# A change to a kernel

A Trainium2 kernel in raw Bass. Each change is traced through the code before it is run; then its result is given, and at the end why.

## The inputs

From the reference program:

~~~python
kernel_name = 'mk_adaln_d1_jaxref_r4_f00bca'
_drawn_inputs = setup_inputs
def setup_inputs(seed: int=0):
    np.random.seed(seed)
    _w = jnp.asarray
    def _L0_attn_setup():
        import jax, jax.numpy as jnp
        import numpy as np
        EPS = 1e-08
        def _combine(c1, c2):
            a1, b1 = c1
            a2, b2 = c2
            return (a1 * a2, a2 * b1 + b2)
        key = jax.random.key(seed)
        ks = jax.random.split(key, 5)
        B, S, D = (4, 512, 256)
        H = 2 * D
        x = jax.random.normal(ks[0], (B, S, D), dtype=jnp.float32)
        rms_scale = jnp.ones((D,), dtype=jnp.float32)
        split_scale = jax.random.uniform(ks[1], (D,), dtype=jnp.float32)
        W_K = jax.random.normal(ks[2], (D, H), dtype=jnp.float32) * D ** (-0.5)
        W_ugg = jax.random.normal(ks[3], (D, 3 * H), dtype=jnp.float32) * D ** (-0.5)
        W_out = jax.random.normal(ks[4], (H, D), dtype=jnp.float32) * H ** (-0.5)
        return {'x': x, 'rms_scale': rms_scale, 'split_scale': split_scale, 'W_K': W_K, 'W_ugg': W_ugg, 'W_out': W_out}
    _L0_attn_in = _L0_attn_setup()
    def _L0_ffn_setup():
        import jax, jax.numpy as jnp
        import numpy as np
        N_EMBED = 256
        FFN_HIDDEN = 1024
        NUM_EXPERTS = 8
        TOP_K = 2
        key = jax.random.key(seed)
        ks = jax.random.split(key, 8)
        d, f, E = (N_EMBED, FFN_HIDDEN, NUM_EXPERTS)
        s_d = 1.0 / np.sqrt(d)
        s_f = 1.0 / np.sqrt(f)
        return {'x': jax.random.normal(ks[0], (2, 512, d), dtype=jnp.float32), 'Wg': jax.random.uniform(ks[1], (d, E), jnp.float32, -s_d, s_d), 'bg': jax.random.uniform(ks[2], (E,), jnp.float32, -s_d, s_d), 'W1': jax.random.uniform(ks[3], (E, d, f), jnp.float32, -s_d, s_d), 'b1': jax.random.uniform(ks[4], (E, f), jnp.float32, -s_d, s_d), 'W2': jax.random.uniform(ks[5], (E, f, d), jnp.float32, -s_f, s_f), 'b2': jax.random.uniform(ks[6], (E, d), jnp.float32, -s_f, s_f)}
    _L0_ffn_in = _L0_ffn_setup()
    _L0_c = _w((lambda *s: np.random.randn(*s).astype(np.float32) * 0.05)(4, 256))
    _L0_wmod = _w((lambda *s: np.random.randn(*s).astype(np.float32) * 0.05)(256, 6 * 256) * 256 ** (-0.5))
    _d = {'L0_attn_x': _L0_attn_in['x'], 'L0_attn_rms_scale': _L0_attn_in['rms_scale'], 'L0_attn_split_scale': _L0_attn_in['split_scale'], 'L0_attn_W_K': _L0_attn_in['W_K'], 'L0_attn_W_ugg': _L0_attn_in['W_ugg'], 'L0_attn_W_out': _L0_attn_in['W_out'], 'L0_ffn_Wg': _L0_ffn_in['Wg'], 'L0_ffn_bg': _L0_ffn_in['bg'], 'L0_ffn_W1': _L0_ffn_in['W1'], 'L0_ffn_b1': _L0_ffn_in['b1'], 'L0_ffn_W2': _L0_ffn_in['W2'], 'L0_ffn_b2': _L0_ffn_in['b2'], 'L0_c': _L0_c, 'L0_wmod': _L0_wmod}
    _x0 = _d['L0_attn_x']
    _d['L0_attn_x'] = jax.random.normal(jax.random.fold_in(jax.random.key(seed), 1), (4, 1024, 256), dtype=_x0.dtype)
    del _x0
    return _d
def setup_inputs(seed=0):
    import zlib
    import numpy as np
    out = dict(_drawn_inputs(seed))
    spreads = {'L0_attn_rms_scale': (1.0, 0.6)}
    factors = {'L0_attn_split_scale': 4.433,
     'L0_attn_W_K': 8.0,
     'L0_ffn_bg': 8.0,
     'L0_ffn_b1': 25.42,
     'L0_ffn_b2': 8.0}
    for name, (base, spread) in spreads.items():
        noise = np.random.default_rng([zlib.crc32(name.encode()), seed]).standard_normal(out[name].shape)
        drawn = base * np.exp(spread * noise) if base else spread * noise
        out[name] = jnp.asarray(drawn.astype(out[name].dtype))
    for name, factor in factors.items():
        out[name] = (out[name] * factor).astype(out[name].dtype)
    return out
~~~

## The kernel

This version passes the check below. Parts that the changes do not touch are left out, as marked.

~~~python
from contextlib import ExitStack
import concourse.bass as bass
from concourse import mybir
F32 = mybir.dt.float32
F32R = mybir.dt.float32r
BF16 = mybir.dt.bfloat16
I32 = mybir.dt.int32
ALU = mybir.AluOpType
ACT = mybir.ActivationFunctionType
AX = mybir.AxisListType.X
D = 256
H = 512
# ... lines 13 to 20 left out
NB = 4
TOK = NG * T
CAP = TOK
MAGIC = 0x5F3759DF
NE0, NE = 5, 8
SPARE = E * CAP + E * 256
SENT = 16 * 8
# ... lines 28 to 37 stand in the diff
    "x2_summed", "x2_mean", "x2_squared", "x2_stats", "x2_scaled", "x2_scaled_last", "h2_ready", "h2_ready_last", "h2_turned", "h2t_copied", "logits_done",
    "chosen", "ranked", "ranks_read", "places_ready", "sent0", "sent4", "sent5", "sent6", "counted", "first_bound", "second_bound",
    "total_counted", "counts_ready", "gate_diff", "gate_sigmoid", "weights_ready", "pad_places", "pads_sent0",
    "pads_sent1", "few_ready", "pads_done", "meta_made", "meta_copied", "gb_loaded", "tick_pool", "tick_sp",
    "raw_loaded0", "raw_loaded1", "split_high1", "split_high2", "split_low1", "split_low2", "rows_loaded",
    "rows_turned", "rows_high", "rows_low", "layer1_done", "gelu_done", "hidden_low", "layer2_done", "y_taken",
    "y_ready", "y_sent0", "y_sent1", "dve_a", "dve_b", "dve_c", "dve_d", "act_own", "pool_own",
)
def build(nc, x, rms, split, W_K, W_ugg, W_out, Wg, bg, W1, b1, W2, b2, c, wmod, out):
# ... lines 47 to 53 left out
    with ExitStack() as ctx:
        def sb(stack, name, shape, dt=F32):
            return stack.enter_context(nc.sbuf_tensor(name, shape, dt))
# ... lines 57 to 60 left out
        ident = sb(ctx, "ident", [128, 128])
# ... lines 62 to 66 left out
        sv = sb(ctx, "sv", [128, 2])
# ... lines 68 to 78 left out
        rin = sb(ctx, "rin", [128, 2, 4])
# ... lines 80 to 109 left out
        tp = [ctx.enter_context(nc.psum_tensor(f"tp{i}", [128, 512], F32)) for i in range(2)]
        mm = [ctx.enter_context(nc.psum_tensor(f"mm{i}", [128, 512], F32)) for i in range(4)]
# ... lines 112 to 120 left out
        xb, hb = [None] * 3, [None] * 4
        xh, xl, wog = [None, None], [None, None], [None, None]
        SH, SL = [None, None], [None, None]
        with ExitStack() as gone:
            sqj = sb(gone, "sqj", [128, 4, D])
            wo = sb(gone, "wo", [128, 4, D])
            wog[0] = sb(gone, "wog0", [128, 4, D])
            xb[2] = sb(gone, "xb2", [128, 4, D])
            hb[0] = sb(gone, "hb0", [128, 4, D])
            hb[1] = sb(gone, "hb1", [128, 4, D])
            xb[0] = sb(gone, "xb0", [128, 4, D])
            xnb = sb(gone, "xnb", [128, 4, D])
            xh[0] = sb(gone, "xh0", [128, 2, T], F32R)
            xl[0] = sb(gone, "xl0", [128, 2, T], F32R)
# ... lines 135 to 140 left out
        with ExitStack() as mixing:
            WH = sb(mixing, "WH", [128, 2, 2048], F32R)
            WL = sb(mixing, "WL", [128, 2, 2048], F32R)
            xh[1] = sb(mixing, "xh1", [128, 2, T], F32R)
            xl[1] = sb(mixing, "xl1", [128, 2, T], F32R)
            xb[1] = sb(mixing, "xb1", [128, 4, D])
            hb[2] = sb(mixing, "hb2", [128, 4, D])
# ... lines 148 to 151 left out
            hb[3] = sb(mixing, "hb3", [128, 4, D])
# ... lines 153 to 169 left out
        wat = wraw[0].rearrange("p (c n) -> p c n", c=2)
# ... lines 171 to 177 left out
        rowsT = tp[0][:, :].rearrange("p (k t) -> p k t", k=2)
        dump = iof[:, 180:196].rearrange("p (j e) -> p j e", j=2)
        S = {name: ctx.enter_context(nc.semaphore("s_" + name)) for name in SEMAPHORES}
        own = {"dve_a": 0, "dve_b": 0, "dve_c": 0, "act_own": 0, "pool_own": 0}
# ... lines 182 to 184 left out
        def bc(ap, j):
            return ap.unsqueeze(1).to_broadcast([128, j, ap.shape[-1]])
        def link(e, ins, name):
            own[name] += 1
            ins.then_inc(S[name], 1)
            e.wait_ge(S[name], own[name])
        def lk(e, ins, name):
            own[name] += 1
            n = own[name]
            ins.then_inc(S[name], 1)
            yield
            e.wait_ge(S[name], n)
        def weave(*chains):
            live = list(chains)
            while live:
                for chain in list(live):
                    if next(chain, "done") == "done":
                        live.remove(chain)
        def some(n, *chains):
            for _ in range(n):
                for chain in chains:
# ... lines 206 to 213 stand in the diff
            return routing(g)[:, 0:4 * E]
        def at_places(g):
            return routing(g)[:, 128:128 + 4 * E]
        def at_base(g):
            return routing(g)[:, 160:160 + E]
        def at_totals():
            return tp[1][:, 256:256 + E]
        def early(i):
            return 0 if i < NE0 else 1
        def split_high(e, n, q):
            r = slice(q * 512, (q + 1) * 512)
# ... lines 225 to 229 left out
            else:
                e.activation(SH[n % 2][:, r], wraw[n % 2][:, r], ACT.Copy).then_inc(done, 1)
        def split_low(e, n, q):
            r = slice(q * 512, (q + 1) * 512)
            e.wait_ge(S["split_high1" if q < 4 else "split_high2"], 4 * n + q % 4 + 1)
            e.tensor_tensor(SL[n % 2][:, r], wraw[n % 2][:, r], SH[n % 2][:, r].bitcast(F32), ALU.subtract)\
# ... lines 236 to 244 left out
        def count_of(e, rs, n):
            k, half = (e.alloc_register(f"{name}{n}") for name in ("tiles", "half"))
            e.reg_alu(half, rs[n // (E // 2)], 5 * (n % (E // 2)), ALU.logical_shift_right)
            e.reg_alu(k, half, 1, ALU.logical_shift_right)
            e.reg_alu(k, k, 15, ALU.bitwise_and)
            e.reg_alu(half, half, 1, ALU.bitwise_and)
            return e.snap(k, min_val=1, max_val=CAP // TE - 1), half
        def more_tiles(e, rs, n, tile):
            k, half = count_of(e, rs, n)
            with e.Fori(0, k):
                tile(False, 2)
            with e.If_ne(half, 0):
# ... lines 257 to 287 left out
        def sp_program(e):
# ... lines 289 to 296 left out
            e.dma_start(xb[0][:, :, :], rows(x_rows, 0)).then_inc(S["x_loaded0"], 16)
            e.dma_start(vrow[0:64, :], b1.rearrange("e (f p) -> (e f) p", p=128)).then_inc(S["vec_loaded"], 16)
            e.dma_start(vrow[64:66, :], rms.rearrange("(c p) -> c p", p=128)).then_inc(S["vec_loaded"], 16)
            e.dma_start(vrow[66:68, :], split.rearrange("(c p) -> c p", p=128)).then_inc(S["vec_loaded"], 16)
            e.dma_start(vrow[68:76, :], c.rearrange("b (c p) -> (b c) p", p=128)).then_inc(S["vec_loaded"], 16)
            e.dma_start(wmod_sb[:, :, 0:512], wmod[:, 0:512].rearrange("(c p) n -> p c n", p=128))\
                .then_inc(S["wmod_loaded"], 16)
# ... lines 304 to 314 stand in the diff
            e.wait_ge(S["mod_written"], 16)
            e.dma_start(mb[:, 0, 2 * D:6 * D], modd[0, 2 * D:6 * D].partition_broadcast(128))\
                .then_inc(S["mod_loaded0"], 16)
            for b in range(1, 3):
                e.dma_start(mb[:, b, :], modd[b, :].partition_broadcast(128)).then_inc(S[f"mod_loaded{b}"], 16)
            e.wait_ge(S["zero_made"], 1)
            for n in range(E):
                e.dma_start(Xd[n * CAP:n * CAP + 128, :], zfill).then_inc(S["pads_zeroed"], 16)
            e.dma_start(Xd[SPARE:SPARE + 128, 0:D], zfill[:, 0:D]).then_inc(S["pads_zeroed"], 16)
            e.wait_ge(S["meta_made"], 4)
# ... lines 325 to 331 stand in the diff
                e.wait_ge(S["x2_ready"], g + 1)
                e.dma_start(rows(out_rows, g), x2b[:, g % 2, :, :]).then_inc(S[f"x2_stored{g % 2}"], 16)
            for g in range(NG):
                if g == 3:
                    e.wait_ge(S["h2_ready"], 2)
                    e.dma_start(mb[:, 0, :], modd[3, :].partition_broadcast(128)).then_inc(S["mod_loaded0"], 16)
                if g + 3 < NG:
# ... lines 339 to 376 left out
            e.wait_ge(S["main_done"], 16 * (NG - 1))
# ... lines 378 to 436 left out
        def pool_program(e):
            e.memset(ident[:, :], 0.0).then_inc(S["const_made"], 1)
# ... lines 439 to 442 left out
            e.affine_select(out=ident[:, :], in_=ident[:, :], compare_op=ALU.not_equal, fill=1.0, base=0,
# ... lines 444 to 469 left out
            e.wait_ge(S["vec_copied"], 1)
            e.tensor_tensor(sv[:, :], vT[:, 64:66], vT[:, 66:68], ALU.mult).then_inc(S["scale_made"], 1)
# ... lines 472 to 486 left out
            def ln1_modulate(g):
                b = g // 2
                if b == 0:
                    e.wait_ge(S["mod0_copied"], 2)
                else:
                    e.wait_ge(S[f"mod_loaded{b % 3}"], 16 * (b // 3 + 1))
                e.wait_ge(S["x_scaled"], g + 1)
                hg = hb[g % 4][:, :, :]
                link(e, e.tensor_tensor(hg, hg, bc(mod(b, 1), 4), ALU.mult), "pool_own")
                if g >= 2:
                    beside(g - 2, 2)
                e.tensor_tensor(hg, hg, bc(mod(b, 0), 4), ALU.add).then_inc(S["h_ready"], 1)
            def gate_wout(b):
                e.wait_ge(S["wout_loaded"], 16)
                e.wait_ge(S[f"mod_loaded{b % 3}"], 16 * (b // 3 + 1))
                past(e, "projected", 8 * (b - 1))
                e.tensor_tensor(wog[b % 2][:, :, :], wo[:, :, :], bc(mod(b, 2), 4), ALU.mult)\
                    .then_inc(S["wout_gated"], 1)
            def gate_h(g):
# ... lines 506 to 511 stand in the diff
                e.tensor_tensor(hg, hg, xb[g % 3][:, :, :], ALU.add).then_inc(S["hx_ready"], 1)
            def ln2_modulate(g):
                b = g // 2
                e.wait_ge(S["x2_scaled"], g + 1)
                hv = h2all[:, 4 * g:4 * g + 4, 0:D]
                link(e, e.tensor_tensor(hv, hv, bc(mod(b, 4), 4), ALU.mult), "pool_own")
                if g + 1 < NG - 1:
                    beside(g + 1, 3)
                e.tensor_tensor(hv, hv, bc(mod(b, 3), 4), ALU.add).then_inc(S["h2_ready"], 1)
            def ln2_modulate_half(half):
                g = NG - 1
                b = g // 2
                e.wait_ge(S["x2_scaled_last"], half + 1)
                for j in range(4 * g + 2 * half, 4 * g + 2 * half + 2):
                    hv = h2all[:, j, 0:D]
                    link(e, e.tensor_tensor(hv, hv, mod(b, 4), ALU.mult), "pool_own")
                    i = e.tensor_tensor(hv, hv, mod(b, 3), ALU.add)
                i.then_inc(S["h2_ready_last"], 1)
            def send(g, half):
                for n in range(4 * half, 4 * half + 4):
# ... lines 532 to 588 left out
            e.wait_ge(S["main_done"], 16 * (NG - 1))
# ... lines 590 to 642 left out
                    else:
                        grow("y_sent0", 16)
                if n:
                    tile(True, 2)
                more_tiles(e, ks, n, tile)
            due("gb_loaded", 32)
            due("y_sent0")
# ... lines 650 to 660 stand in the diff
            def ln1_scale(g):
                e.wait_ge(S["x_stats"], g + 1)
                past(e, "x2_ready", g - 3)
# ... lines 664 to 675 stand in the diff
                e.wait_ge(S["rms_ready"], g + 1)
                past(e, "xn_turned", 2 * g)
                for j in range(4):
                    i = e.activation(xnb[:, j, :], hb[g % 4][:, j, :], ACT.Copy, scale=rin[:, g % 2, j:j + 1])
                i.then_inc(S["xn_ready"], 1)
            def xn_high(g):
                for k in range(2):
                    e.wait_ge(S["xn_turned"], 2 * g + k + 1)
                    past(e, "main_done", 16 * (g - 1))
                    e.activation(xh[g % 2][:, k, :], tp[k][:, :], ACT.Copy).then_inc(S["xn_high"], 1)
            def gates_in(g, hc):
# ... lines 687 to 689 left out
                link(e, e.activation(kb[:, hc, 0:1], kb[:, hc, T:T + 1] if g % 2 else zcol[:, :], ACT.Copy), "act_own")
                e.wait_ge(S["main_done"], 4 * n + 1)
                e.activation(kb[:, hc, 1:T + 1], mm[0][:, :], ACT.Sigmoid).then_inc(S["k_ready"], 1)
                e.wait_ge(S["main_done"], 4 * n + 2)
                past(e, "u_gated", n - 1)
                e.activation(sgi[:, n % 2, :], mm[1][:, :], ACT.Sigmoid).then_inc(S["in_gated"], 1)
            def gate_out(g, hc):
                n = 4 * g + hc
                e.wait_ge(S["main_done"], 4 * n + 4)
                e.activation(mm[3][:, :], mm[3][:, :], ACT.Sigmoid).then_inc(S["out_gated"], 1)
# ... lines 700 to 707 left out
            def ln2_scale(g):
                e.wait_ge(S["x2_stats"], g + 1)
                e.wait_ge(S["pads_zeroed"], 16 * (E + 2))
                for j in range(4):
                    scale, bias = (rsn2[:, g % 2, q, j:j + 1] for q in range(2))
                    i = e.activation(h2all[:, 4 * g + j, 0:D], x2b[:, g % 2, j, :], ACT.Identity, scale=scale, bias=bias)
                i.then_inc(S["x2_scaled"], 1)
            def ln2_scale_half(half):
                g = NG - 1
                e.wait_ge(S["x2_stats"], NG)
                for j in range(2 * half, 2 * half + 2):
                    scale, bias = (rsn2[:, g % 2, q, j:j + 1] for q in range(2))
                    i = e.activation(h2all[:, 4 * g + j, 0:D], x2b[:, g % 2, j, :], ACT.Identity, scale=scale, bias=bias)
                i.then_inc(S["x2_scaled_last"], 1)
                if half:
                    e.sem_inc(S["x2_scaled"], 1)
            def h2t_copy(g):
                past(e, "logits_done", g)
                for k in range(2):
                    e.wait_ge(S["h2_turned"], 2 * g + k + 1)
                    e.activation(h2T[:, k, :], tp[k][:, :], ACT.Copy).then_inc(S["h2t_copied"], 1)
            def h2t_copy_half(g, half):
                past(e, "logits_done", g)
                e.wait_ge(S["h2_turned"], 2 * g + half + 1)
                e.activation(h2T[:, :, half * 256:(half + 1) * 256], tp[1][:, :].rearrange("p (k t) -> p k t", k=2), ACT.Copy)\
                    .then_inc(S["h2t_copied"], 1)
            def gate_sigmoid(g):
# ... lines 735 to 738 left out
                else:
                    e.activation(sgw[:, :, :], exw[:, :, :], ACT.Tanh, scale=0.5).then_inc(S["gate_sigmoid"], 1)
            def high_rows():
                due("rows_turned", 1)
                e.activation(fh[:, :, :], rowsT, ACT.Copy).then_inc(S["rows_high"], 1)
            e.wait_ge(S["const_made"], 4)
            e.activation(gl[:, :], zcol[:, :], ACT.Sigmoid)
            e.wait_ge(S["vec_turned"], 1)
            e.activation(vT[:, :], tp[0][:, 0:76], ACT.Copy).then_inc(S["vec_copied"], 1)
# ... lines 748 to 763 stand in the diff
                    h2t_copy(g - 2)
                gate_out(g, 0)
                if g == NG - 1:
                    e.wait_ge(S["projected"], 4 * (NG - 2))
                    e.wait_ge(S["hx_ready"], NG - 1)
                    for q in range(4, 8):
                        split_high(e, 0, q)
# ... lines 771 to 776 left out
                if g == 0:
                    ln1_square(1)
                elif g + 1 < NG:
                    ln1_xn(g + 1)
# ... lines 781 to 790 left out
                if g == 0:
                    ln1_xn(1)
# ... lines 793 to 796 left out
                if g + 1 < NG:
                    xn_high(g + 1)
# ... lines 799 to 801 left out
                if g + 2 < NG:
                    ln1_square(g + 2)
# ... lines 804 to 807 left out
            def gelu(n, f, parts):
                c_ = slice(0, 128 * parts)
# ... lines 810 to 812 left out
                e.activation(hh[:, f, c_], mm[f % 4][:, c_], ACT.Gelu_apprx_tanh, bias=bias)
                e.activation(mm[f % 4][:, c_], mm[f % 4][:, c_], ACT.Gelu_apprx_tanh, bias=bias)\
# ... lines 815 to 851 left out
            for n in range(E):
                def tile(first, parts):
                    for f in range(NF):
                        gelu(n, f, parts)
                        if first and n + 1 < E and f >= 4:
                            split_high(e, n + 1, f)
                    high_rows()
                if n:
                    tile(True, 2)
# ... lines 861 to 874 stand in the diff
                    for k in range(2):
                        for t, (a, b) in enumerate(((WH, xh), (WH, xl), (WL, xh))):
                            i = e.matmul(mm[q][:, :], a[:, k, c0:c0 + 128], b[g % 2][:, k, :],
                                         start=(k == 0 and t == 0), stop=(k == 1 and t == 2))
                    i.then_inc(S["main_done"], 1)
            def main(g, hc):
                main_part(g, hc, 0)
                main_part(g, hc, 1)
            def turn_xn(g):
                e.wait_ge(S["xn_ready"], g + 1)
                e.wait_ge(S["vec_copied"], 1)
                past(e, "xn_low", 2 * g)
                past(e, "ranks_read", g - 2)
                for k in range(2):
                    for j in range(4):
                        i = e.transpose(tp[k][:, j * 128:(j + 1) * 128], xnb[:, j, k * 128:(k + 1) * 128], ident[:, :])
                    i.then_inc(S["xn_turned"], 1)
            def project(g, hc):
# ... lines 893 to 897 left out
                for j in range(4):
                    i = e.matmul(yb[j // 2][:, (j % 2) * D:(j % 2 + 1) * D], og[:, n % 2, j * 128:(j + 1) * 128],
                                 wog[(g // 2) % 2][:, hc, :], start=(hc == 0 and j % 2 == 0), stop=(hc == 3),
                                 skip_group_check=True)
                i.then_inc(S["projected"], 1)
            def turn_h2(g):
                e.wait_ge(S["h2_ready"], g + 1)
                e.wait_ge(S["xn_low"], 2 * min(g + 3, NG))
                past(e, "ranks_read", g)
                for k in range(2):
                    for j in range(4):
                        i = e.transpose(tp[k][:, j * 128:(j + 1) * 128],
                                        h2all[:, 4 * g + j, k * 128:(k + 1) * 128], ident[:, :])
                    i.then_inc(S["h2_turned"], 1)
            def turn_h2_half(g, half):
                if g == NG - 1:
                    e.wait_ge(S["h2_ready_last"], half + 1)
# ... lines 915 to 917 left out
                e.wait_ge(S["h2t_copied"], 2 * g + half)
                for k in range(2):
                    for j in range(2):
                        i = e.transpose(tp[1][:, k * 256 + j * 128:k * 256 + (j + 1) * 128],
                                        h2all[:, 4 * g + 2 * half + j, k * 128:(k + 1) * 128], ident[:, :])
# ... lines 923 to 932 left out
            def rank(g):
# ... lines 934 to 938 left out
                e.matmul(o, upper[:, :], flat, start=True, stop=False, skip_group_check=True)
                for q in range(1, 4):
                    e.matmul(o[:, E * q:4 * E], ones[:, :], flat[:, 0:E * (4 - q)], start=False, stop=False,
                             skip_group_check=True)
                i = e.matmul(o, ones[:, :], bc(csum[:, :], 4), start=False, stop=True, skip_group_check=True)
                if g in (NG - 3, NG - 2):
                    i = e.matmul(at_base(g), ones[:, :], csum[:, :], start=True, stop=True, skip_group_check=True)
                if g == NG - 1:
                    for j in range(4):
                        e.matmul(at_totals(), ones[:, :], selb[:, j, :], start=(j == 0), stop=False, skip_group_check=True)
                    i = e.matmul(at_totals(), ones[:, :], csum[:, :], start=False, stop=True, skip_group_check=True)
                i.then_inc(S["ranked"], 1)
            def turn():
                due("rows_loaded", 32)
                for k in range(2):
                    for j in range(2):
                        i = e.transpose(rowsT[:, k, j * 128:(j + 1) * 128], xin[:, j, k * 128:(k + 1) * 128], ident[:, :])
                i.then_inc(S["rows_turned"], 1)
            def layer1(n, f):
# ... lines 958 to 960 left out
                for k in range(2):
                    for t, (a, b) in enumerate(((w1h, fh), (w1h, fl), (w1l, fh))):
                        i = e.matmul(mm[f % 4][:, 0:TE], a[:, k, f * 128:(f + 1) * 128], b[:, k, :],
                                     start=(k == 0 and t == 0), stop=(k == 1 and t == 2))
                i.then_inc(S["layer1_done"], 1)
            def layer2(n, f, parts):
# ... lines 967 to 969 left out
                for j in range(parts):
                    for t, (a, b) in enumerate(((hh, w2h), (hh, w2l), (hl, w2h))):
                        i = e.matmul(yb[0][:, j * D:(j + 1) * D], a[:, f, j * 128:(j + 1) * 128], b[:, f, :],
                                     start=(f == 0 and j == 0 and t == 0), stop=(f == NF - 1 and t == 2),
                                     skip_group_check=True)
# ... lines 975 to 977 left out
            e.transpose(tp[0][:, 0:76], vrow[:, :], ident[0:76, 0:76]).then_inc(S["vec_turned"], 1)
            e.wait_ge(S["c_silu"], 1)
            e.wait_ge(S["wmod_loaded"], 16)
            for to, c0 in ((mm[3], D), (yb[0], 0)):
                for k in range(2):
                    i = e.matmul(to[:, 0:D], scT[:, k, 0:1].to_broadcast([128, 128]), wmod_sb[:, k, c0:c0 + D],
                                 start=(k == 0), stop=(k == 1))
                i.then_inc(S["mod_made"], 1)
            for n in range(3):
                if n == 1:
                    e.wait_ge(S["wmod2_loaded"], 16)
                for k in range(2):
# ... lines 990 to 996 stand in the diff
                if g >= 2:
                    turn_h2(g - 2)
                main_part(g, 0, 1)
                if g >= 1:
                    project(g - 1, 3)
                if g >= 2:
                    logits(g - 2)
# ... lines 1004 to 1013 left out
                else:
                    turn_xn(g + 1)
# ... lines 1016 to 1022 left out
            for i in range(NE):
# ... lines 1024 to 1027 left out
                for f in range(NF):
                    if i == 0 and f < 4:
                        emptied, _ = KINDS[f]
# ... lines 1031 to 1080 left out
        def dve_program(e):
            due, grow, to_registers = counter(e, "dve", ("gelu_done", "rows_high", "layer2_done", "y_taken", "y_sent0", "y_sent1",
                                                         "rows_loaded", "gb_loaded", "dve_d"))
            def rsqrt(v, y, a):
                yield from lk(e, e.tensor_scalar(a.bitcast(I32), v.bitcast(I32), 1, None, ALU.logical_shift_right), "dve_a")
                yield from lk(e, e.tensor_scalar(y.bitcast(I32), a.bitcast(I32), -1, MAGIC, ALU.mult, ALU.add), "dve_a")
                for _ in range(3):
                    yield from lk(e, e.tensor_tensor(a, y, y, ALU.mult), "dve_a")
                    yield from lk(e, e.scalar_tensor_tensor(a, a, -0.5, v, ALU.mult, ALU.mult), "dve_a")
                    yield from lk(e, e.scalar_tensor_tensor(y, a, 1.5, y, ALU.add, ALU.mult), "dve_a")
            def moments(src, q, y, free, free_n, ready):
                for j in range(4):
                    i = e.bn_stats(bst[:, q, j, :], src[:, j, :])
                yield from lk(e, i, "dve_a")
                for j in range(4):
                    i = e.bn_aggr(mv[:, q, j, :], bst[:, q, j, :])
                yield from lk(e, i, "dve_a")
                v, a = nt[:, 2 * q, :], nt[:, 2 * q + 1, :]
                yield from lk(e, e.tensor_scalar(v, mv[:, q, :, 1], 1e-5, None, ALU.add), "dve_a")
# ... lines 1100 to 1103 left out
            def ln1_stats(g):
                e.wait_ge(S[X_LOADED[g % 3]], 16 * (g // 3 + 1))
                yield from moments(xb[g % 3][:, :, :], 0, rsn[:, g % 2, :, :], "x_scaled", g - 1, "x_stats")
            def ln1_norm(g):
                e.wait_ge(S["h_squared"], g + 1)
                v, y, a, d = (nt[:, q, :] for q in range(4, 8))
                yield from lk(e, e.tensor_scalar(v, ss[:, g % 2, :], 1.0 / D, 1e-34, ALU.mult, ALU.max), "dve_a")
                yield from rsqrt(v, y, a)
                yield from lk(e, e.tensor_tensor(d, v, y, ALU.mult), "dve_a")
# ... lines 1113 to 1123 stand in the diff
                    yield from lk(e, e.scalar_tensor_tensor(t, m, -1.0, m, ALU.mult, ALU.max), name)
                    yield from lk(e, e.tensor_scalar(m, m, 0.0, 2.0, ALU.is_ge, ALU.mult), name)
                    yield from lk(e, e.tensor_scalar(t, t, 0.25, None, ALU.max), name)
                    yield from lk(e, e.scalar_tensor_tensor(m, m, -1.0, t, ALU.add, ALU.mult), name)
                e.wait_ge(S["mod_copied"], 3)
                for n in (1, 4):
                    m = modr[:, n * D:(n + 1) * D]
                    e.tensor_scalar(m, m, 1.0, None, ALU.add)
                weave(guard(2, mtmp[:, 0, :], "dve_a"), guard(5, mtmp[:, 1, :], "dve_b"))
                e.sem_inc(S["mod_guarded"], 1)
            def xn_low(g):
                for k in range(2):
                    e.wait_ge(S["xn_high"], 2 * g + k + 1)
                    e.tensor_tensor(xl[g % 2][:, k, :], tp[k][:, :], xh[g % 2][:, k, :].bitcast(F32), ALU.subtract)\
                        .then_inc(S["xn_low"], 1)
            def low_rows():
                due("rows_high", 1)
                e.tensor_tensor(fl[:, :, :], rowsT, fh[:, :, :].bitcast(F32), ALU.subtract).then_inc(S["rows_low"], 1)
# ... lines 1142 to 1144 left out
            def recur(g, hc):
                n = 4 * g + hc
                e.wait_ge(S["in_gated"], n + 1)
                e.wait_ge(S["main_done"], 4 * n + 3)
                e.tensor_tensor(mm[2][:, :], mm[2][:, :], sgi[:, n % 2, :], ALU.mult).then_inc(S["u_gated"], 1)
                e.wait_ge(S["k_ready"], n + 1)
                e.wait_ge(S["u_gated"], n + 1)
                e.scalar_tensor_tensor(mm[2][:, :], kb[:, hc, 1:T + 1], 1.0, mm[2][:, :], ALU.subtract, ALU.mult)\
                    .then_inc(S["w_ready"], 1)
                e.wait_ge(S["w_ready"], n + 1)
                e.tensor_tensor_scan(ob[:, :], kb[:, hc, 0:T], mm[2][:, :], cy[:, hc:hc + 1] if g % 2 else 0.0,
# ... lines 1156 to 1159 left out
                e.tensor_tensor(og[:, n % 2, :], ob[:, :], mm[3][:, :], ALU.mult).then_inc(S["o_gated"], 1)
                if g % 2 == 0:
                    link(e, e.tensor_copy(cy[:, hc:hc + 1], ob[:, T - 1:T]), "dve_a")
            def add_y(g):
# ... lines 1164 to 1169 left out
                for j in range(4):
                    i = e.scalar_tensor_tensor(x2b[:, g % 2, j, :], hb[g % 4][:, j, :], 1.0,
                                               yb[j // 2][:, (j % 2) * D:(j % 2 + 1) * D], ALU.mult, ALU.subtract,
# ... lines 1173 to 1176 left out
            def ln2_stats(g):
# ... lines 1178 to 1180 left out
                yield from lk(e, e.tensor_scalar(v, sm2[:, 2, :], 1.0 / D, 1e-5, ALU.mult, ALU.add), "dve_a")
# ... lines 1182 to 1184 left out
            def top2(g):
# ... lines 1186 to 1195 left out
                yield from lk(e, e.tensor_tensor(Lg[:, :, :], at_logits(g).rearrange("p (j e) -> p j e", j=4),
                                                 bc(bgb[:, :], 4), ALU.add), "dve_b")
# ... lines 1198 to 1205 left out
                e.tensor_tensor(exw[:, :, 0:E], Lg[:, :, :], wide(m1), ALU.subtract)
                yield
                e.tensor_tensor(exw[:, :, E], m2, m1, ALU.subtract).then_inc(S["gate_diff"], 1)
# ... lines 1209 to 1263 left out
            def pads_go(n0, n1):
                t, x_, v = (prex[:, q, :, n0:n1] for q in range(1, 4))
                dmp = dump[:, :, n0:n1]
                link(e, e.tensor_tensor(t, x_, dmp, ALU.subtract), "dve_a")
                link(e, e.tensor_tensor(t, t, v, ALU.mult), "dve_a")
                link(e, e.tensor_tensor(t, t, dmp, ALU.add), "dve_a")
                e.tensor_scalar(prei[:, :, n0:n1], t, float(DW // MW), float(D // MW), ALU.mult, ALU.add)\
                    .then_inc(S["pad_places"], 1)
            def pads():
                x_, v = prex[:, 2, :, :], prex[:, 3, :, :]
                link(e, e.tensor_tensor(x_, rt[:, 2, 0:2, :], tq.unsqueeze(2).to_broadcast([128, 2, E]), ALU.subtract),
                     "dve_a")
                link(e, e.tensor_tensor(v, x_, ebase[:, 0:2, :], ALU.is_ge), "dve_a")
                link(e, e.scalar_tensor_tensor(v, selb[:, 0:2, :], 0.5, v, ALU.is_lt, ALU.mult), "dve_a")
                pads_go(0, 1)
            def pads_where():
                a, x_, v = (prex[:, q, :, :] for q in (0, 2, 3))
                link(e, e.tensor_tensor(a, ebase[:, 0:2, :], bc(nf[:, 0, :], 2), ALU.add), "dve_a")
                link(e, e.tensor_tensor(a, x_, a, ALU.is_ge), "dve_a")
                link(e, e.tensor_tensor(v, v, a, ALU.mult), "dve_a")
                pads_go(1, E)
            def counts():
                yield from lk(e, e.tensor_scalar(nf[:, 1, :], nf[:, 0, :], -128.0, None, ALU.add), "dve_a")
                e.tensor_scalar(nmint[:, :], nf[:, 1, :], 0.0, None, ALU.max).then_inc(S["counts_ready"], 1)
                yield
                yield from lk(e, e.tensor_reduce(kf3[:, 2:3], nf[:, 1, :], AX, ALU.min), "dve_a")
                e.tensor_scalar(few[:, :], kf3[:, 2:3], 0.0, None, ALU.is_lt).then_inc(S["few_ready"], 1)
                yield
            def tile_counts():
                e.tensor_scalar(less[:, 0:1], bounds[:, 5:6], float(TE), None, ALU.subtract)
                yield
                yield from lk(e, e.tensor_scalar(less[:, 1:2], bounds[:, 9:10], float(CAP), None, ALU.subtract), "dve_a")
                yield from lk(e, e.tensor_tensor(nf[:, :, 0:2], nf[:, :, 0:2], bc(less[:, :], 2), ALU.subtract), "dve_a")
                yield from lk(e, e.tensor_tensor(ncmp[:, :, :, :], nf[:, :, :].unsqueeze(3).to_broadcast([128, 2, E, 14]),
                                                 thr.unsqueeze(1).to_broadcast([128, 2, E, 14]), ALU.is_gt), "dve_a")
                yield from lk(e, e.tensor_reduce(kf2[:, :, :], ncmp[:, :, :, :], AX, ALU.add), "dve_a")
                yield from lk(e, e.scalar_tensor_tensor(kf2[:, 0, :], kf2[:, 0, :], 2.0, kf2[:, 1, :], ALU.add, ALU.add), "dve_a")
                yield from lk(e, e.tensor_tensor(kf2[:, 0, :], kf2[:, 0, :], iof[:, 196:204], ALU.mult), "dve_a")
                yield from lk(e, e.tensor_reduce(kf3[:, 0:2], kf2[:, 0, :].rearrange("p (h i) -> p h i", h=2), AX, ALU.add), "dve_a")
                e.tensor_copy(kpk[:, :], kf3[:, 0:2]).then_inc(S["counts_ready"], 1)
                yield
# ... lines 1305 to 1322 stand in the diff
                    weave(ln1_stats(1))
                elif g + 2 < NG:
                    weave(ln1_stats(g + 2), ln1_norm(g + 1))
                elif g + 1 < NG:
                    weave(ln1_norm(g + 1))
                else:
                    e.wait_ge(S["x2_ready"], NG - 2)
# ... lines 1330 to 1343 left out
                if g + 1 < NG:
                    xn_low(g + 1)
                else:
                    e.wait_ge(S["xn_turned"], 2 * NG)
# ... lines 1348 to 1356 left out
            def hidden(f, parts):
                w_ = slice(0, 128 * parts)
                due("gelu_done", 1)
                e.tensor_tensor(hl[:, f, w_], mm[f % 4][:, w_], hh[:, f, w_].bitcast(F32), ALU.subtract)\
# ... lines 1361 to 1376 left out
            def result(b2row, parts, fresh):
                due("layer2_done", NF)
                e.tensor_tensor(ytmp[:, 0:parts, :], yb[0][:, 0:parts * D].rearrange("p (j d) -> p j d", j=parts),
                                bc(b2row, parts), ALU.add).then_inc(S["y_taken"], 1)
# ... lines 1381 to 1392 left out
            e.wait_ge(S["main_done"], 16 * NG)
# ... lines 1394 to 1397 left out
            for i in range(NE):
# ... lines 1399 to 1402 left out
                for f in range(NF):
# ... lines 1404 to 1408 left out
                    if i == 0 and f in (3, 4):
                        some(3, choice)
                    if i == 0 and f >= 5:
                        some(2, choice, spread)
                    if i == 1 and f == 0:
                        weave(spread)
                    if i == 1 and f >= 2:
                        some(2, places)
                        some(1, shares)
# ... lines 1418 to 1421 left out
                    if i == 2 and f >= 3:
                        some(3, second)
                    if i == 3 and f in range(1, 7):
                        some(2, last_places)
                        some(1, last_shares)
# ... lines 1427 to 1432 left out
                    if i == 5 and f < 5:
                        some(2, loops)
# ... lines 1435 to 1440 left out
                if i == 0:
                    weave(choice)
                    some(4, spread)
# ... lines 1444 to 1504 left out
~~~

## The check

Each version is built for the chip and then run in the instruction-level simulator with its race detector on. The run must end, and the outputs must be finite and agree with the reference within bounds. A version can fail by a data race, a semaphore race, a deadlock, NaN or inf, wrong values, a read of memory that it has not written, or a refusal by the build. The simulator fills memory that was never written with NaN and refuses most reads of bytes that still belong to an earlier tile.

## Change 1, to the kernel above

~~~diff
--- before.py
+++ after.py
@@ -28,10 +28,11 @@
 KINDS = (("k_ready", 0), ("in_gated", 2), ("scanned", 1), ("o_gated", 3))
 X_LOADED = ("x_loaded0", "x_loaded1", "x_loaded2")
 SEMAPHORES = (
-    "x_loaded0", "x_loaded1", "x_loaded2", "wk_loaded", "wugg_loaded", "wout_loaded", "wmod_loaded", "wmod2_loaded",
+    "x_loaded0", "x_loaded1", "x_loaded2", "wk_loaded", "wugg_loaded1", "wugg_loaded2", "wugg_loaded3", "wout_loaded", "wmod_loaded", "wmod2_loaded",
     "vec_loaded", "gate_loaded", "b2_loaded0", "b2_loaded1", "const_made", "iota_made", "vec_turned", "vec_copied", "c_sigmoid",
     "c_silu", "scale_made", "mod_made", "mod0_copied", "mod_copied", "mod_guarded", "mod_written", "mod_loaded0",
     "mod_loaded1", "mod_loaded2", "zero_made", "pads_zeroed", "w_high", "w_low", "wout_gated",
+    "x_first_scaled", "h_first", "xn_first_ready", "xn_first_turned", "xn_first_high", "xn_first_low",
     "x_stats", "x_scaled", "h_ready", "h_squared", "rms_ready", "xn_ready", "xn_turned", "xn_high", "xn_low",
     "hx_ready", "main_done", "in_gated", "k_ready", "out_gated", "u_gated", "w_ready", "scanned",
     "o_gated", "projected", "x2_ready", "x2_stored0", "x2_stored1",
@@ -206,8 +207,8 @@
                     next(chain, None)
         def mod(b, n):
             return mb[:, b % 3, n * D:(n + 1) * D]
-        def kinds_of(part):
-            return slice(0, H) if part == 0 else slice(H, 4 * H)
+        def kind_of(q):
+            return slice(KINDS[q][1] * H, (KINDS[q][1] + 1) * H)
         def routing(g):
             return tp[0 if g < NG - 2 else 1]
         def at_logits(g):
@@ -304,11 +305,14 @@
             e.dma_start(wat[:, :, 0:H], W_K.rearrange("(c p) n -> p c n", p=128)).then_inc(S["wk_loaded"], 16)
             e.dma_start(wmod_sb[:, :, 512:1536], wmod[:, 512:1536].rearrange("(c p) n -> p c n", p=128))\
                 .then_inc(S["wmod2_loaded"], 16)
-            e.dma_start(wat[:, :, H:4 * H], W_ugg.rearrange("(c p) n -> p c n", p=128)).then_inc(S["wugg_loaded"], 16)
-            e.dma_start(wo[:, :, :], W_out.rearrange("(c p) n -> p c n", p=128)).then_inc(S["wout_loaded"], 16)
+            for q in range(1, 4):
+                c0 = (KINDS[q][1] - 1) * H
+                e.dma_start(wat[:, :, kind_of(q)], W_ugg[:, c0:c0 + H].rearrange("(c p) n -> p c n", p=128))\
+                    .then_inc(S[f"wugg_loaded{q}"], 16)
             e.dma_start(wg[:, :, :], Wg.rearrange("(c p) n -> p c n", p=128)).then_inc(S["gate_loaded"], 16)
             e.dma_start(bgb[:, :], bg.partition_broadcast(128)).then_inc(S["gate_loaded"], 16)
             e.dma_start(xb[1][:, :, :], rows(x_rows, 1)).then_inc(S["x_loaded1"], 16)
+            e.dma_start(wo[:, :, :], W_out.rearrange("(c p) n -> p c n", p=128)).then_inc(S["wout_loaded"], 16)
             e.dma_start(xb[2][:, :, :], rows(x_rows, 2)).then_inc(S["x_loaded2"], 16)
             e.wait_ge(S["mod_guarded"], 1)
             e.dma_start(modd, modr).then_inc(S["mod_written"], 16)
@@ -325,7 +329,7 @@
             e.dma_start(Xd[SPARE:SPARE + 128, D:DW], prem[:, 0, :]).then_inc(S["pads_zeroed"], 16)
             e.dma_start(b2e[:, :], b2[0:1, :].rearrange("e d -> (e d)").partition_broadcast(128))\
                 .then_inc(S["b2_loaded0"], 16)
-            e.wait_ge(S["w_low"], 4)
+            e.wait_ge(S["w_low"], 8)
             load_w1(0)
             load_w2(0)
             def store_x2(g):
@@ -506,6 +510,8 @@
                 b = g // 2
                 e.wait_ge(S[f"mod_loaded{b % 3}"], 16 * (b // 3 + 1))
                 e.wait_ge(S["xn_ready"], g + 1)
+                if g == 0:
+                    e.wait_ge(S["xn_first_ready"], 1)
                 e.wait_ge(S[X_LOADED[g % 3]], 16 * (g // 3 + 1))
                 hg = hb[g % 4][:, :, :]
                 link(e, e.tensor_tensor(hg, hg, bc(mod(b, 2), 4), ALU.mult), "pool_own")
@@ -650,11 +656,12 @@
             due("y_sent1")
         def act_program(e):
             due, grow, to_registers = counter(e, "act", ("layer1_done", "layer2_done", "rows_turned"))
-            def weights_high(part, k):
-                cols = kinds_of(part)
-                e.wait_ge(S[("wk_loaded", "wugg_loaded")[part]], 16)
+            def weights_high(q):
+                cols = kind_of(q)
+                e.wait_ge(S[f"wugg_loaded{q}" if q else "wk_loaded"], 16)
                 e.wait_ge(S["scale_made"], 1)
-                e.activation(WH[:, k, cols], wat[:, k, cols], ACT.Copy, scale=sv[:, k:k + 1]).then_inc(S["w_high"], 1)
+                for k in range(2):
+                    e.activation(WH[:, k, cols], wat[:, k, cols], ACT.Copy, scale=sv[:, k:k + 1]).then_inc(S["w_high"], 1)
             def mod_rows(n):
                 e.wait_ge(S["mod_made"], n + 3)
                 e.activation(modr[:, n * 512:(n + 1) * 512], mm[n][0:NB, :], ACT.Copy).then_inc(S["mod_copied"], 1)
@@ -664,12 +671,16 @@
                 for j in range(4):
                     i = e.activation(hb[g % 4][:, j, :], xb[g % 3][:, j, :], ACT.Identity,
                                      scale=rsn[:, g % 2, 0, j:j + 1], bias=rsn[:, g % 2, 1, j:j + 1])
+                    if g == 0 and j == 1:
+                        i.then_inc(S["x_first_scaled"], 1)
                 i.then_inc(S["x_scaled"], 1)
             def ln1_square(g):
-                e.wait_ge(S["h_ready"], g + 1)
+                e.wait_ge(*((S["h_ready"], g + 1) if g else (S["h_first"], 1)))
                 past(e, "rms_ready", g - 1)
                 past(e, "h_squared", g)
                 for j in range(4):
+                    if g == 0 and j == 2:
+                        e.wait_ge(S["h_ready"], 1)
                     i = e.activation(sqj[:, j, :], hb[g % 4][:, j, :], ACT.Square, accum_out=ss[:, g % 2, j:j + 1])
                 i.then_inc(S["h_squared"], 1)
             def ln1_xn(g):
@@ -748,16 +759,25 @@
             e.wait_ge(S["vec_copied"], 1)
             e.activation(sgc[:, :], vT[:, 68:76], ACT.Sigmoid).then_inc(S["c_sigmoid"], 1)
             ln1_scale(0)
-            weights_high(0, 0)
-            weights_high(0, 1)
+            weights_high(0)
+            ln1_square(0)
             mod_rows(0)
-            ln1_square(0)
-            weights_high(1, 0)
-            weights_high(1, 1)
-            ln1_xn(0)
+            weights_high(1)
             mod_rows(1)
             mod_rows(2)
-            xn_high(0)
+            e.wait_ge(S["rms_ready"], 1)
+            for j in range(2):
+                i = e.activation(xnb[:, j, :], hb[0][:, j, :], ACT.Copy, scale=rin[:, 0, j:j + 1])
+            i.then_inc(S["xn_first_ready"], 1)
+            weights_high(2)
+            e.wait_ge(S["xn_first_turned"], 1)
+            for k in range(2):
+                i = e.activation(xh[0][:, k, 0:256], tp[k][:, 0:256], ACT.Copy)
+            i.then_inc(S["xn_first_high"], 1)
+            for k in range(2):
+                e.wait_ge(S["xn_turned"], k + 1)
+                e.activation(xh[0][:, k, 256:512], tp[k][:, 256:512], ACT.Copy).then_inc(S["xn_high"], 1)
+            weights_high(3)
             for g in range(NG):
                 gates_in(g, 0)
                 if g >= 2:
@@ -861,14 +881,36 @@
                 more_tiles(e, ks, n, tile)
         def pe_program(e):
             due, grow, to_registers = counter(e, "pe", ("hidden_low", "y_taken", "rows_loaded", "rows_low"))
+            def main_first():
+                c0 = KINDS[0][1] * H
+                e.wait_ge(S["w_low"], 2)
+                e.wait_ge(S["mod_copied"], 1)
+                for half in range(2):
+                    if half:
+                        e.wait_ge(S["xn_low"], 2)
+                    else:
+                        e.wait_ge(S["xn_first_low"], 1)
+                    t_ = slice(half * 256, (half + 1) * 256)
+                    for k in range(2):
+                        for t, (a, b) in enumerate(((WH, xh), (WH, xl), (WL, xh))):
+                            i = e.matmul(mm[0][:, t_], a[:, k, c0:c0 + 128], b[0][:, k, t_],
+                                         start=(half == 0 and k == 0 and t == 0), stop=(k == 1 and t == 2),
+                                         skip_group_check=True)
+                i.then_inc(S["main_done"], 1)
             def main_part(g, hc, part):
                 n = 4 * g + hc
-                e.wait_ge(S["xn_low"], 2 * g + 2)
-                e.wait_ge(S["w_low"], 4)
-                if n == 0:
-                    e.wait_ge(S["mod_copied"], 3)
-                    e.wait_ge(S["mod0_copied"], 2)
+                if n:
+                    e.wait_ge(S["xn_low"], 2 * g + 2)
                 for q in range(2 * part, 2 * part + 2):
+                    if n == 0 and q == 0:
+                        main_first()
+                        continue
+                    if n == 0:
+                        e.wait_ge(S["w_low"], 2 * q + 2)
+                        if q < 3:
+                            e.wait_ge(S["mod_copied"], q + 1)
+                        else:
+                            e.wait_ge(S["mod0_copied"], 2)
                     emptied, kind = KINDS[q]
                     past(e, emptied, n)
                     c0 = kind * H + hc * 128
@@ -990,7 +1032,17 @@
                     i = e.matmul(mm[n][0:NB, :], scT[:, k, :], wmod_sb[:, k, n * 512:(n + 1) * 512],
                                  start=(k == 0), stop=(k == 1))
                 i.then_inc(S["mod_made"], 1)
-            turn_xn(0)
+            e.wait_ge(S["xn_first_ready"], 1)
+            e.wait_ge(S["vec_copied"], 1)
+            for k in range(2):
+                for j in range(2):
+                    i = e.transpose(tp[k][:, j * 128:(j + 1) * 128], xnb[:, j, k * 128:(k + 1) * 128], ident[:, :])
+            i.then_inc(S["xn_first_turned"], 1)
+            e.wait_ge(S["xn_ready"], 1)
+            for k in range(2):
+                for j in range(2, 4):
+                    i = e.transpose(tp[k][:, j * 128:(j + 1) * 128], xnb[:, j, k * 128:(k + 1) * 128], ident[:, :])
+                i.then_inc(S["xn_turned"], 1)
             for g in range(NG):
                 last = g == NG - 1
                 main_part(g, 0, 0)
@@ -1113,11 +1165,16 @@
                 yield from lk(e, e.tensor_scalar(d, d, 1e-8, None, ALU.add), "dve_a")
                 past(e, "xn_ready", g - 1)
                 e.reciprocal(rin[:, g % 2, :], d).then_inc(S["rms_ready"], 1)
-            def weights_low(part, k):
-                cols = kinds_of(part)
-                e.wait_ge(S["w_high"], 2 * part + k + 1)
-                e.scalar_tensor_tensor(WL[:, k, cols], wat[:, k, cols], sv[:, k:k + 1], WH[:, k, cols].bitcast(F32),
-                                       ALU.mult, ALU.subtract).then_inc(S["w_low"], 1)
+            def weights_low(q):
+                cols = kind_of(q)
+                for k in range(2):
+                    e.wait_ge(S["w_high"], 2 * q + k + 1)
+                    e.scalar_tensor_tensor(WL[:, k, cols], wat[:, k, cols], sv[:, k:k + 1], WH[:, k, cols].bitcast(F32),
+                                           ALU.mult, ALU.subtract).then_inc(S["w_low"], 1)
+            def first_scale(half):
+                h_ = hb[0][:, 2 * half:2 * half + 2, :]
+                yield from lk(e, e.tensor_tensor(h_, h_, bc(mod(0, 1), 2), ALU.mult), "dve_a")
+                e.tensor_tensor(h_, h_, bc(mod(0, 0), 2), ALU.add).then_inc(S["h_ready" if half else "h_first"], 1)
             def mod_guards():
                 def guard(n, t, name):
                     m = modr[:, n * D:(n + 1) * D]
@@ -1305,18 +1362,34 @@
             weave(ln1_stats(0))
             e.wait_ge(S["mod_made"], 1)
             e.tensor_scalar(mb[:, 0, D:2 * D], mm[3][:, 0:D], 1.0, None, ALU.add).then_inc(S["mod0_copied"], 1)
+            e.wait_ge(S["mod0_copied"], 1)
+            e.wait_ge(S["x_first_scaled"], 1)
+            halves = [first_scale(half) for half in range(2)]
+            some(1, halves[0])
+            e.wait_ge(S["x_scaled"], 1)
+            some(1, halves[1])
             e.wait_ge(S["mod_made"], 2)
             e.tensor_copy(mb[:, 0, 0:D], yb[0][:, 0:D]).then_inc(S["mod0_copied"], 1)
             e.wait_ge(S["mod0_copied"], 2)
-            e.wait_ge(S["x_scaled"], 1)
-            link(e, e.tensor_tensor(hb[0][:, :, :], hb[0][:, :, :], bc(mod(0, 1), 4), ALU.mult), "dve_a")
-            e.tensor_tensor(hb[0][:, :, :], hb[0][:, :, :], bc(mod(0, 0), 4), ALU.add).then_inc(S["h_ready"], 1)
-            weights_low(0, 0)
-            weights_low(0, 1)
+            some(1, halves[0])
+            some(1, halves[1])
+            weights_low(0)
             weave(ln1_norm(0))
-            weights_low(1, 0)
-            weights_low(1, 1)
-            xn_low(0)
+            e.wait_ge(S["rms_ready"], 1)
+            for j in range(2, 4):
+                i = e.tensor_scalar(xnb[:, j, :], hb[0][:, j, :], rin[:, 0, j:j + 1], None, ALU.mult)
+            i.then_inc(S["xn_ready"], 1)
+            weights_low(1)
+            e.wait_ge(S["xn_first_high"], 1)
+            for k in range(2):
+                i = e.tensor_tensor(xl[0][:, k, 0:256], tp[k][:, 0:256], xh[0][:, k, 0:256].bitcast(F32), ALU.subtract)
+            i.then_inc(S["xn_first_low"], 1)
+            for k in range(2):
+                e.wait_ge(S["xn_high"], k + 1)
+                e.tensor_tensor(xl[0][:, k, 256:512], tp[k][:, 256:512], xh[0][:, k, 256:512].bitcast(F32), ALU.subtract)\
+                    .then_inc(S["xn_low"], 1)
+            weights_low(2)
+            weights_low(3)
             for g in range(NG):
                 if g == 0:
                     mod_guards()
~~~

### Trace

1. Hunks in order.
 - Semaphores: `wugg_loaded` becomes three, and six `*_first*` names are added.
 - `kinds_of(part)` becomes `kind_of(q)`.
 - SP: the W_ugg load is cut in three, `wo` loads after `xb[1]`, and the `w_low` wait goes from 4 to 8.
 - Pool `gate_h`: an extra wait at g=0.
 - ACT: `weights_high(q)`; `x_first_scaled`; `ln1_square(0)` in two halves; the prologue writes `xnb` rows 0,1 and copies `tp[k]` columns 0:256, then 256:512.
 - PE: `main_first` on `mm[0]`; `main_part` waits per q; transposes in two halves of `tp[0]`, `tp[1]`.
 - DVE: `weights_low(q)`, `first_scale`, `xnb` rows 2,3, `xl[0]` in two halves.

2. W_ugg loads. KINDS gives kinds 0, 2, 1, 3. For q=1, c0 = H and the target is columns 1024:1536; for q=2, c0 = 0 and the target is 512:1024; for q=3, c0 = 2H and the target is 1536:2048. Each `wat` column is written once, under its own semaphore, and `weights_high(q)` waits for that one. Sources and targets agree.

3. Weight counts. Does each `w_low` threshold cover the weights that are read? `w_high` rises to 2, 4, 6, 8 with q, and `weights_low(q)` waits for `2*q+k+1`. PE waits 2 in `main_first`, then `2*q+2` = 4, 6, 8. For n>0 the wait is gone, but PE has already passed 8 at n=0, q=3. SP overwrites `wraw` after 8, the last reader. Closed.

4. PSUM left by the modulation rows. `mm[0]`, `mm[1]` and `mm[2]` were written by `mod_made` matmuls and read by `mod_rows`; PE waits `mod_copied` 1, 2, 3 before q=0, 1, 2. `mm[3]` is read by DVE before `mod0_copied`, and q=3 waits for 2. Each bank is drained before its reuse.

5. `main_first` accumulation. Only half 0, k=0, t=0 has start. By the Trainium skill's page on PSUM, that clears the written bits of the whole 2 KiB bank over the written quadrants. Columns 256:512 therefore find clear bits at half 1, overwrite once and then add. One start for two disjoint column groups is the idiom given there. Half 0 waits `xn_first_low`, half 1 `xn_low` 2; both follow the matching ACT copies. The sums are right.

6. `first_scale`. `some(1, halves[0])` issues the multiply of rows 0,1 after `mod0_copied` 1 and `x_first_scaled` 1; the second follows `x_scaled` 1. After `mod0_copied` 2 each generator resumes, waits its own captured `dve_a` count, and adds. `h_first` then `h_ready` reach 1. ACT squares rows 0,1 after `h_first`, and rows 2,3 after `h_ready`. Closed.

7. Cyclic waits? ACT order: weights 0, square 0, mod 0, weights 1, mods 1,2, xn rows 0,1, weights 2, first copy, second copies, weights 3. DVE order: scales, weights_low 0, norm 0, xn rows 2,3, weights_low 1, first low, second low, weights_low 2,3. `xn_ready` needs only `rms_ready`; `xn_turned` needs `xn_ready`; each wait points to an earlier item in the other queue. PE's modulation matmuls precede the turns. No cycle.

8. `xn_ready` now rises from DVE first, then from ACT at g=1. Could ACT's increment meet the PE wait for 1? `ln1_xn(1)` runs `past(e, "xn_turned", 2)`, and `xn_turned` 2 follows PE's wait. Ordered. `gate_h(0)` overwrites `hb[0]` after both `xn_ready` 1 and `xn_first_ready` 1, so both readers are done. `rin` slot 0 is rewritten at g=2 after `h_squared` 3, whose ACT instruction follows ACT's `xn_first_turned` wait, itself past the rows 0,1 copies.

9. The turned halves share banks. `tp[k]` is [128, 512] F32, 2048 bytes, exactly one bank each. PE writes columns 0:256 and raises `xn_first_turned`. It then runs `e.wait_ge(S["xn_ready"], 1)` and transposes j=2,3 into `tp[k]` columns 256:512. ACT meanwhile does `weights_high(2)`, waits `xn_first_turned` 1, and reads `tp[k][:, 0:256]`. Does anything order PE's second write against that read? `xn_ready` comes from DVE's two `tensor_scalar`s, which wait `rms_ready` 1 and not `xn_first_high`. ACT's first read waits nothing of `xn_turned`. Neither side waits for the other: a late `wugg_loaded2` or an early one decides which goes first. The bytes are disjoint, but bank and partitions are the same.

10. The same place, one step on. After `xn_first_high` rises, DVE reads `tp[0][:, 0:256]` for `xl`. ACT goes straight to `e.wait_ge(S["xn_turned"], k + 1)`, probably already met, and reads `tp[0][:, 256:512]`. These two start from nearly the same event, on one bank, over all four quadrants, with nothing between them. The removed form had ACT read `tp[1]` while DVE read `tp[0]`; the bank split that kept them apart has gone. The Trainium skill's page on PSUM says two different engines on one bank and quadrant collide even at disjoint columns, PE write against ScalarE read and ScalarE read against VectorE read alike, and that the guard has to be by bank.

11. Remaining: `xl`/`xh` write halves are disjoint in SBUF; `turn_xn(1)` waits `xn_low` 2, which follows every read of `tp`. The `wo` move keeps its semaphore. Operands are legal: DVE takes one PSUM input, and `xnb` is SBUF.

12. Weighing: values, counts and progress hold in the printed lines. The open item is the shared bank of `tp[0]` and `tp[1]`: unordered PE write against ACT read, then ACT read against DVE read. Bytes never overlap, so a detector that compares only bytes would accept it; one that judges by bank would stop here. The forecast is a bank conflict during the prologue.

Verdict before the run: it fails with a data race (chance of passing: 39 in 100).

### Result

The version failed with a data race.

~~~text
PsumBankConflict: PSUM bank conflict (core 0): Activation READ(tp0) and the earlier PE WRITE(tp0) both use PSUM bank 0, partitions 0-31, and nothing orders them: the earlier instruction is PE instruction #17 and engine Activation is only synchronized with PE instructions through #15.
Prior Instruction I-5199 :  PE Matmult out=[dt.float32@tp0_set+384:[[512, 128], [1, 128]]] in=[dt.float32@ident_set:[[128, 128], [1, 128]], dt.float32@xnb_set+768:[[1024, 128], [1, 128]]] start_tensor_calc=True stop_tensor_calc=True is_transpose=True tile_size=(128, 128) tile_position=(0, 0)  update:S[s_xn_turned]++1
Current Instruction I-2840 : ACT Activation wait:S[s_xn_first_turned]>=1 out=[dt.float32r@xh0_set:[[1024, 128], [1, 256]]] in=[dt.float32@tp0_set:[[512, 128], [1, 256]], 0, 1, 0] func=ActivationFunctionType.Copy 
~~~

## Trying a fix

Step 9 found this: PE's `xn_turned` transpose (`tp0_set+384`, PE #17) and ACT's `xn_first_turned` copy share bank 0, partitions 0-31; ACT is synchronized only through #15. Step 10 names its sibling. Each half needs its own bank, so the overlap stays.

~~~diff
--- before.py
+++ after.py
@@ -773,9 +773,9 @@
             e.wait_ge(S["xn_first_turned"], 1)
             for k in range(2):
-                i = e.activation(xh[0][:, k, 0:256], tp[k][:, 0:256], ACT.Copy)
+                i = e.activation(xh[0][:, k, 0:256], tp[0][:, k * 256:(k + 1) * 256], ACT.Copy)
             i.then_inc(S["xn_first_high"], 1)
+            e.wait_ge(S["xn_turned"], 2)
             for k in range(2):
-                e.wait_ge(S["xn_turned"], k + 1)
-                e.activation(xh[0][:, k, 256:512], tp[k][:, 256:512], ACT.Copy).then_inc(S["xn_high"], 1)
+                e.activation(xh[0][:, k, 256:512], tp[1][:, k * 256:(k + 1) * 256], ACT.Copy).then_inc(S["xn_high"], 1)
             weights_high(3)
             for g in range(NG):
@@ -1037,10 +1037,12 @@
             for k in range(2):
                 for j in range(2):
-                    i = e.transpose(tp[k][:, j * 128:(j + 1) * 128], xnb[:, j, k * 128:(k + 1) * 128], ident[:, :])
+                    i = e.transpose(tp[0][:, k * 256 + j * 128:k * 256 + (j + 1) * 128],
+                                    xnb[:, j, k * 128:(k + 1) * 128], ident[:, :])
             i.then_inc(S["xn_first_turned"], 1)
             e.wait_ge(S["xn_ready"], 1)
             for k in range(2):
                 for j in range(2, 4):
-                    i = e.transpose(tp[k][:, j * 128:(j + 1) * 128], xnb[:, j, k * 128:(k + 1) * 128], ident[:, :])
+                    i = e.transpose(tp[1][:, k * 256 + (j - 2) * 128:k * 256 + (j - 1) * 128],
+                                    xnb[:, j, k * 128:(k + 1) * 128], ident[:, :])
                 i.then_inc(S["xn_turned"], 1)
             for g in range(NG):
@@ -1383,9 +1385,11 @@
             e.wait_ge(S["xn_first_high"], 1)
             for k in range(2):
-                i = e.tensor_tensor(xl[0][:, k, 0:256], tp[k][:, 0:256], xh[0][:, k, 0:256].bitcast(F32), ALU.subtract)
+                i = e.tensor_tensor(xl[0][:, k, 0:256], tp[0][:, k * 256:(k + 1) * 256],
+                                    xh[0][:, k, 0:256].bitcast(F32), ALU.subtract)
             i.then_inc(S["xn_first_low"], 1)
+            e.wait_ge(S["xn_high"], 2)
             for k in range(2):
-                e.wait_ge(S["xn_high"], k + 1)
-                e.tensor_tensor(xl[0][:, k, 256:512], tp[k][:, 256:512], xh[0][:, k, 256:512].bitcast(F32), ALU.subtract)\
+                e.tensor_tensor(xl[0][:, k, 256:512], tp[1][:, k * 256:(k + 1) * 256],
+                                xh[0][:, k, 256:512].bitcast(F32), ALU.subtract)\
                     .then_inc(S["xn_low"], 1)
             weights_low(2)
~~~

The first half lives only in `tp[0]` and the second only in `tp[1]`. Waiting for `xn_turned` 2 and `xn_high` 2 hands the whole second bank from PE to ACT to DVE. Both totals stay 2, and no new cycle appears. A wrong column offset would spoil values, but all six ranges match. The main risk is a fault in another part of change 1, or in left-out lines, that the first stop hid. Chance of passing: 83 in 100.

The patched version passed the check.

The passing run confirms the printed layout: the first half in `tp[0]`, the second in `tp[1]`, each passed on whole from PE to ACT to DVE. It was not run on a chip. The patch cures the fault. It gives up the second half's hand-over per k, which one shared bank forbids. No other printed place needs mending. The hunks for step 10's pair were not tested alone.

## Why change 1 failed

The deciding rule is that accesses of two engines to one bank and quadrant must be ordered whatever the columns; it is in the message and on the Trainium skill's PSUM page. Before the change, ACT waited for `xn_turned` k+1 and DVE for `xn_high` k+1, so each bank passed on whole. On a chip, overlap in time would harm: that page measures `PSUM_COLLISION` with wrong data.

The trace in hindsight. The forecast of the trace was right, and steps 9 and 10 decided it; both hold. The result settles step 12's doubt about the detector: it judges by bank and partitions, since the reported columns do not overlap. Step 10's pair, ACT reading `tp[0][:, 256:512]` beside DVE reading `tp[0][:, 0:256]`, follows from the code, but the failing run stopped before reporting it. The patched version does not have it, because ACT then reads `tp[1]` while DVE reads `tp[0]`.

To carry over. When a change splits a PSUM tile's fill and drain into column halves so that engines can overlap, check that the halves lie in different banks or different quadrants, or that semaphores order every two accesses by different engines, two reads included; disjoint columns do not separate them.
